# A change to a kernel

A Trainium2 kernel in raw Bass. Each change is traced through the code before it is run; then its result is given, and at the end why.

## The inputs

From the reference program:

~~~python
kernel_name = 'mk_prb_d1_jaxref_r8_6c5516'
~~~

The reference program's inputs, by name, type and shape:

~~~text
L0_attn_hidden_states: float32 [4, 1024, 128]
L0_attn_Wq: float32 [128, 128]
L0_attn_bq: float32 [128]
L0_attn_Wk: float32 [32, 128]
L0_attn_bk: float32 [32]
L0_attn_Wv: float32 [32, 128]
L0_attn_bv: float32 [32]
L0_attn_Wo: float32 [128, 128]
L0_attn_bo: float32 [128]
L0_ffn_w_gate: int32 [384, 128]
L0_ffn_w_up: int32 [384, 128]
L0_ffn_w_down: int32 [128, 384]
~~~

## The kernel

This version passes the check below. Parts that the changes do not touch are left out, as marked.

~~~python
from contextlib import ExitStack
import concourse.bass as bass
from concourse import mybir
F32 = mybir.dt.float32
BF16 = mybir.dt.bfloat16
I32 = mybir.dt.int32
ALU = mybir.AluOpType
ACT = mybir.ActivationFunctionType
AX = mybir.AxisListType
B, T, D = 4, 1024, 128
H, G = 16, 4
HD = D // H
KV = H // G
HID = 384
P = 128
W = 512
NT = T // P
NTT = B * NT
NG = B * KV
PARTS = 3
BLOCKS = ((0, 1), (0, 0), (0, 2), (1, 0), (1, 1), (2, 0))
MAX_ROW = len(BLOCKS) * HD
SCORE_ROW = MAX_ROW + PARTS
E_ROWS = 64
PAIRS = G // 2
NH = T // W
HT = NT // NH
STEPS = NH * NT
HW = W // 2
SLOTS = 2
HU = G * HT * 2
AU = NH * HU
PER = AU // STEPS
LEAD = 48
S_BANKS = 3
RING = 4
FIRST_RING = 3
SG = G * STEPS
CH = T * B // NG
CT = CH // P
FC = HID // P
VC = 32
SCALE = HD ** -0.5
DEQUANT = 1.0 / 127.0
EPS = 1e-5
C_S0, C_Q, C_K = 0, 2 * D, 4 * D
C_V = C_K + 2 * 32
C_O = C_V + 32
C_ALL = C_O + D
B_S0, B_S1, B_Q, B_V = 0, 2, 4, 6
Q_ROWS = P - HD * KV
PROJECTED = (1, 0, 2, 3)
assert len(PROJECTED) == B
PE_XN, PE_S1, PE_V, PE_VT, PE_Q = (3, 5, 7, 9), (11, 13, 15, 17), (19, 21), (23, 24), tuple(range(26, 42, 2))
NEG_BEHIND = HU + 1
MAX, GATE, UP, DOWN, NEG_T, CTX, STAGE, PROJ = "max", "gate", "up", "down", "neg_T", "ctx", "stage", "proj"
JOB_AT = {1: (GATE, 0), 2: (UP, 0), 3: (GATE, 1), 4: (UP, 1), 5: (NEG_T, 1), 6: (GATE, 2), 7: (UP, 2), 8: (CTX, 0),
          10: (DOWN, 0), 11: (DOWN, 1), 13: (NEG_T, 0), 16: (CTX, 1)}
MIDDLE = (GATE, UP, DOWN, PROJ)
OUTS = 2 * B
def output_steps(u):
    return {9: (STAGE, u), 12: (PROJ, 2 * u), 14: (PROJ, 2 * u + 1)}
OUT_AT = {KV * (b + 1) + 1 + h: output_steps(2 * b + h) for b in range(B - 1) for h in range(2)}
OUT_AT[NG - 1] = output_steps(OUTS - 2)
def ahead(jobs):
    return 2 if jobs and jobs[0][0] in MIDDLE else 3
def step_order(g, s):
    units = [(MAX, n) for n in range(PER * s + LEAD, PER * (s + 1) + LEAD) if g < NG - 1 or n < AU]
    jobs = [JOB_AT[s]] if s in JOB_AT and (g < NG - 1 or JOB_AT[s] != (NEG_T, 0)) else []
    jobs += [OUT_AT[g][s]] if g in OUT_AT and s in OUT_AT[g] else []
    n = ahead(jobs)
    return units[:n] + jobs + units[n:]
def group_order(g):
    if g < 0:
        return [(MAX, AU + LEAD + i) for i in range(PER)]
    order = [o for s in range(1, STEPS + (g < NG - 1)) for o in step_order(g, s)]
    if g == NG - 1:
        order += [JOB_AT[STEPS], (STAGE, OUTS - 1), (PROJ, 2 * OUTS - 2), (PROJ, 2 * OUTS - 1)]
    return order
def ring_slots(g):
    return sum(len(group_order(k)) for k in range(g))
def unit(a):
    h, r = divmod(a, AU // NH)
    return h, (1, 0, 3, 2)[r % G], r // (2 * G), r // G % 2
def score_bank(u):
    return u % S_BANKS if u < SG - 1 else 1
def score_before(u):
    return max(v for v in range(-SG, u) if score_bank(v % SG) == score_bank(u))
def attention_swiglu(nc, x, wf, wi, biases, bo, tables, identity, out):
    q_rows = nc.dram_tensor("q_rows", (NG, G, len(BLOCKS), HD, T), BF16, kind="Internal").ap()
    k_rows = nc.dram_tensor("k_rows", (NG, len(BLOCKS), HD, T), BF16, kind="Internal").ap()
    with ExitStack() as ctx:
        def sb(name, shape, dt=F32):
            return ctx.enter_context(nc.sbuf_tensor(name, shape, dt))
        def sem(name):
            return ctx.enter_context(nc.semaphore(name))
        def sems(name, n=2):
            return [sem(f"{name}{i}") for i in range(n)]
        ident = sb("ident", [P, P])
        ident16 = sb("ident16", [P, P], BF16)
# ... lines 101 to 108 left out
        ctx_all = sb("ctx_all", [P, NT, NG, G * HD])
# ... lines 110 to 114 left out
        kc = [sb(f"kc{i}", [P, T], BF16) for i in range(2)]
        probs = sb("probs", [P, SLOTS, G, W])
        acc_sb = sb("acc_sb", [P, NH, W])
# ... lines 118 to 127 left out
        rec = sb("rec", [P, NH, HT, G])
# ... lines 129 to 139 left out
                    for i in range(2))
        part = sb("part", [P, 2, PARTS, T], BF16)
        v_T = sb("v_T", [P, T])
        raw = [sb("raw0", [P, 2, T])[:, :, :],
               xn[:, 0:2, :, :].rearrange("p n t d -> p n (t d)"),
               xn[:, 2:4, :, :].rearrange("p n t d -> p n (t d)"), sb("raw", [P, 2, T])[:, :, :]]
        ctx_T = v_T
        acc_ps = ctx.enter_context(nc.psum_tensor("acc_ps", [P, W], F32))
        banks = ctx.enter_context(nc.psum_tensor("banks", [P, S_BANKS + RING, W], F32))
        s_ps = banks[:, 0:4, :].rearrange("p (n h) w -> p n h w", n=2)
        xnt_banks = (banks[:, 0, :], acc_ps[:, :])
        def bank(slot):
            return banks[:, S_BANKS + (slot + PER) % RING, :]
        def first_bank(slot):
            return banks[:, 4 + (slot - LEAD - 1) % FIRST_RING, :]
        def first_slot(a):
            return a + (a > NEG_BEHIND)
        x_in = sems("x_in", B)
        w_in = sem("w_in")
        const_in = sem("const_in")
        ffn_in = sem("ffn_in")
        ones_set = sem("ones_set")
        ones_done = sem("ones_done")
        stat = sem("stat")
        sd_done = sem("sd_done")
# ... lines 165 to 197 left out
        max_done = sem("max_done")
# ... lines 199 to 204 left out
        exp_done = sem("exp_done")
        pv_done = sem("pv_done")
        acc_copied = sem("acc_copied")
        ffn_up = sem("ffn_up")
        gu_done = sem("gu_done")
        gated_done = sem("gated_done")
        hid_done = sem("hid_done")
        ffn_down = sem("ffn_down")
        y_done = sem("y_done")
        ctx_ps = sem("ctx_ps")
        rec_done = sem("rec_done")
        normed = sem("normed")
        ctx_T_ps = sem("ctx_T_ps")
        ctx_T_done = sem("ctx_T_done")
        o_ps = sem("o_ps")
        o_done = sem("o_done")
        out_stored = sem("out_stored")
        NEG = 4
        NEG_ROWS = PARTS * PAIRS * HT
        Q_STEPS = 7
        DMAS = 16 * 2 * 2
        DMAS_C = 16 * 2 * (NH + 1)
        BLOCK_DMAS = 16 * len(BLOCKS)
        block = ctx.enter_context(nc.Block())
        def context_half(g, h):
            return ctx_all[:, h * HT:(h + 1) * HT, g, :].rearrange("p t (j d) -> p t j d", j=G)
        def normalise(eng, ops, b, done, halves=1):
            for t in range(NT):
                n = b * NT + t
                last = ops.tensor_scalar(xn[:, b, t, :], y_all[:, n, :], rstd[:, n:n + 1], shift[:, n:n + 1],
                                         ALU.mult, ALU.add)
                if (t + 1) % (NT // halves) == 0:
                    last.then_inc(done, 1)
        HALF = [slice(h * W, (h + 1) * W) for h in range(2)]
        @block.sync
        def _(sp):
            for b in range(B):
                sp.dma_start(y_all[:, b * NT:(b + 1) * NT, :],
                             x[b].rearrange("(t p) d -> p t d", p=P)).then_inc(x_in[b], 16)
            def load_k(g, k_buf, loaded):
                for e in range(2):
                    sp.dma_start(k_buf[e * E_ROWS:e * E_ROWS + MAX_ROW, :],
                                 k_rows[g].rearrange("b d t -> (b d) t")).then_inc(loaded, 16)
            def load_q(g, q_buf, loaded):
                for e in range(2):
                    heads = q_rows[g].rearrange("(a e) b d t -> e (b d) a t", e=2)[e]
                    rows = slice(e * E_ROWS, e * E_ROWS + MAX_ROW)
                    if q_buf in qa:
                        sp.dma_start(q_buf[rows, :, :], heads).then_inc(loaded, 16)
                    else:
                        for h in range(NH):
                            sp.dma_start(q_buf[rows, h, :, :], heads[:, :, h * W:(h + 1) * W]).then_inc(loaded, 16)
            def load_parts(g, q_buf, k_buf, loaded):
                load_k(g, k_buf, loaded)
                load_q(g, q_buf, loaded)
            def load_neg(g, h, par):
                sp.wait_ge(neg_T_done, NH * g + h + 1)
                for e in range(2):
                    rows = qc[par][e * E_ROWS + MAX_ROW:e * E_ROWS + SCORE_ROW, h, :, :]
                    sp.dma_start(rows.rearrange("n a c -> n (a c)"),
                                 neg_max_T[e * NEG_ROWS:(e + 1) * NEG_ROWS, :]).then_inc(neg_loaded, 16)
            def store_k(g, rows, slot, n, stored):
                for i, (c, _) in enumerate(BLOCKS):
                    if c == n:
                        sp.dma_start(k_rows[g, i, :, :], part[rows, slot, n, :]).then_inc(stored, 16)
            def store_q(g, rows, slot, n, stored):
                for i, (_, c) in enumerate(BLOCKS):
                    if c == n:
                        sp.dma_start(q_rows[g, :, i, :, :].rearrange("g j d t -> (g j) d t"),
                                     part[rows, slot, n, :]).then_inc(stored, 16)
            ready = (part_hi, part_mid, part_lo)
            for n in range(PARTS):
# ... lines 277 to 289 left out
            def group(g, par, left):
                if left > 1:
                    sp.wait_ge(pv_done, STEPS * g + SLOTS)
                    load_parts(g + 1, qc[1 - par], kc[1 - par], qc_loaded[1 - par])
                load_neg(g, 1, par)
                if g == 0:
                    sp.wait_ge(q_step, Q_STEPS)
                    for n in range(PARTS):
                        store_k(slice(KV, NG), slice(P - Q_ROWS, P), 1, n, k_stored[1])
                        store_q(slice(KV - 1, KV), slice(0, P - Q_ROWS), 1, n, q_stored_too[1])
                if g == 1:
                    sp.wait_ge(k_stored[1], BLOCK_DMAS)
                    sp.wait_ge(q_stored_too[1], BLOCK_DMAS)
                if left > 2:
                    sp.wait_ge(a_ready, AU * (g + 1))
                    load_parts(g + 2, qa[par], ka[par], qa_loaded[par])
                if left > 1:
                    load_neg(g + 1, 0, 1 - par)
            for g in range(NG):
                group(g, g % 2, min(3, NG - g))
            for u in range(2 * OUTS):
                sp.wait_ge(o_done, u + 1)
                sp.dma_start(out[u // 4, (u % 4) * HW:(u % 4 + 1) * HW, :].rearrange("(t p) d -> p t d", p=P),
                             y_all[:, u * HT // 2:(u + 1) * HT // 2, :]).then_inc(out_stored, 16)
            sp.wait_ge(out_stored, 16 * 2 * OUTS)
        @block.gpsimd
        def _(pool):
            for i in range(2):
                for e in range(2):
                    nc.gpsimd.memset(kc[i][e * E_ROWS + 32:(e + 1) * E_ROWS, :], 1.0).then_inc(ones_set, 1)
            pool.wait_ge(ones_set, 4)
            pool.sem_inc(q_stored, 1)
# ... lines 322 to 354 left out
            def by_e(tile):
                return tile.rearrange("p (e c) -> p e c", e=2)
# ... lines 357 to 373 left out
            def copy_v(g, par):
                nc.gpsimd.tensor_copy(v_grp[par][:, :, 0:HD], v_all[:, :, g, :]).then_inc(v_grp_done, 1)
# ... lines 376 to 387 left out
            def later(b):
                split_later(b)
                for i, (_, n) in enumerate(BLOCKS):
                    pool.dma_start(q_rows[b * KV:(b + 1) * KV, :, i, :, :].rearrange("g j d t -> (g j) d t"),
                                   part[:, (b + 1) % 2, n, :]).then_inc(q_dma, 16)
                pool.wait_ge(q_dma, BLOCK_DMAS * b)
                pool.sem_inc(q_stored, 2)
            def hidden(g, c):
                n = FC * g + c
                if c == 0:
                    pool.wait_ge(ffn_down, CT * (g + 1))
                pool.wait_ge(gu_done, 3 * (n + 1))
                nc.gpsimd.tensor_tensor(gated[:, c, :], gu[:, c, 0:CH], gu[:, c, CH:2 * CH],
                                        ALU.mult).then_inc(gated_done, 1)
                pool.wait_ge(gated_done, 2 * n + 1)
                nc.gpsimd.tensor_tensor(th[:, c, :], th[:, c, :], gated[:, c, :], ALU.mult).then_inc(gated_done, 1)
                pool.wait_ge(gated_done, 2 * n + 2)
                nc.gpsimd.tensor_tensor(hid[:, c, :], th[:, c, :], gated[:, c, :], ALU.add).then_inc(hid_done, 1)
            def group(g, par):
                split_max(g, 1)
                for c in range(FC):
                    hidden(g, c)
                if g + 1 < NG:
                    split_max(g + 1, 0)
                if g + 1 < B:
                    later(g + 1)
                if g + 2 < NG:
                    pool.wait_ge(pv_done, STEPS * (g + 1) + SLOTS)
                    copy_v(g + 2, par)
            for g in range(NG):
                group(g, g % 2)
        @block.scalar
        def _(act):
            act.dma_start(ident[:, :], identity).then_inc(w_in, 16)
            act.dma_start(wf_sb[:, :], wf).then_inc(w_in, 16)
            act.dma_start(bias_sb[:, :], biases).then_inc(const_in, 16)
            act.dma_start(rope[:, :, :], tables).then_inc(const_in, 16)
            act.dma_start(bo_sb[:, :], bo.partition_broadcast(P)).then_inc(const_in, 16)
            act.dma_start(wi_sb[:, :], wi).then_inc(ffn_in, 16)
            act.sem_inc(exp_done, G)
            def root(tiles, n):
                act.wait_ge(stat, n)
                nc.scalar.activation(sd[:, tiles], ve[:, tiles], ACT.Sqrt).then_inc(sd_done, 1)
            def copy_xn_T(b):
                for h in range(2):
                    act.wait_ge(xnt_ps, 2 * b + h + 1)
                    nc.scalar.activation(xn_T[:, b * T + h * W:b * T + (h + 1) * W], xnt_banks[h],
                                         ACT.Copy).then_inc(xnt_done, 1)
            def split_high(h):
                act.wait_ge(rope_sum, h + 1)
                nc.scalar.activation(part[:, 0, 0, HALF[h]], rot[:, HALF[h]], ACT.Copy).then_inc(part_hi, 1)
            def split_mid(h):
                act.wait_ge(part_res, h + 1)
                nc.scalar.activation(part[:, 0, 1, HALF[h]], res[:, HALF[h]], ACT.Copy).then_inc(part_mid, 1)
            def copy_later(i, n):
                col = (B_Q if i else B_S1) + n
                act.wait_ge(q_ps, 2 * PROJECTED.index(i) + n + 1)
                nc.scalar.activation(raw[i][:, n, :], s_ps[:, n, :, :].rearrange("p a c -> p (a c)"), ACT.Identity,
                                     bias=bias_sb[:, col:col + 1]).then_inc(raw_done, 1)
            def copy_neg(g, h, ps):
                act.wait_ge(neg_T_ps, NH * g + h + 1)
                nc.scalar.activation(neg_max_T[:, :], ps.bitcast(BF16)[0:PARTS * G * HT, 0:P],
                                     ACT.Copy, scale=-1.0).then_inc(neg_T_done, 1)
            def copy_ctx_T(u, ps):
                if u > 1:
                    act.wait_ge(o_ps, 2 * (u - 1))
                act.wait_ge(ctx_T_ps, u + 1)
                nc.scalar.activation(ctx_T[:, (u % 2) * W:(u % 2 + 1) * W], ps, ACT.Copy).then_inc(ctx_T_done, 1)
            def exps(g, s, heads):
                for j in heads:
                    if j == 0:
                        act.wait_ge(pv_done, STEPS * g + s + 1)
                    act.wait_ge(scores_ready, SG * g + G * s + j + 1)
                    nc.scalar.activation(probs[:, s % SLOTS, j, :], banks[:, score_bank(G * s + j), :], ACT.Exp,
                                         scale=SCALE).then_inc(exp_done, 1)
            root(slice(0, NT), 2 * NT + 1)
            copy_xn_T(0)
            root(slice(NT, 2 * NT), 4 * NT + 2)
            split_high(0)
            split_high(1)
            split_mid(0)
            split_mid(1)
            copy_xn_T(1)
            act.wait_ge(const_in, 48)
            copy_later(1, 0)
            root(slice(2 * NT, NTT), 2 * NTT + 3)
            nc.scalar.preload_act_table(ACT.Exp)
            copy_later(1, 1)
            act.wait_ge(rstd_done, 3)
            for t in range(NT):
                n = (B - 1) * NT + t
                last = nc.scalar.activation(xn[:, B - 1, t, :], y_all[:, n, :], ACT.Identity,
                                            bias=shift[:, n:n + 1], scale=rstd[:, n:n + 1])
            last.then_inc(xn_done_act, 1)
            for b in range(2, B):
                copy_xn_T(b)
            for n in range(2):
                copy_later(0, n)
            act.wait_ge(vt_ps, 1)
            nc.scalar.activation(v_T[:, :], s_ps[:, 0, :, :], ACT.Identity,
                                 bias=bias_sb[:, B_V:B_V + 1]).then_inc(vt_done, 1)
            act.wait_ge(v_ps, 1)
            nc.scalar.activation(v_all[:, :, :, :], s_ps[:, 1, :, :], ACT.Copy).then_inc(v_done, 1)
            for i in PROJECTED[2:]:
                for n in range(2):
                    if (i, n) == (PROJECTED[-1], 0):
                        copy_neg(0, 0, first_bank(NEG_BEHIND + 1))
                    copy_later(i, n)
            act.wait_ge(rope_sum, 2)
            exps(0, 0, range(G))
            def group(g, left):
                slot = ring_slots(g)
                for s in range(1, STEPS + (left > 1)):
                    after = (g + (s + 1) // STEPS, (s + 1) % STEPS)
                    more = s + 1 < STEPS or left > 1
                    todo = step_order(g, s)
                    n_ahead = ahead([o for o in todo if o[0] != MAX])
                    if more:
                        exps(*after, range(n_ahead))
                    for kind, n in todo:
                        if kind == GATE:
                            act.wait_ge(hid_done, FC * g + n + 1)
                            act.wait_ge(ffn_up, 2 * (FC * g + n) + 1)
                            nc.scalar.activation(th[:, n, :], bank(slot)[:, 0:CH], ACT.Tanh,
                                                 scale=0.5).then_inc(gu_done, 1)
                            nc.scalar.activation(gu[:, n, 0:CH], bank(slot)[:, 0:CH], ACT.Copy).then_inc(gu_done, 1)
                        if kind == UP:
                            act.wait_ge(ffn_up, 2 * (FC * g + n) + 2)
                            nc.scalar.activation(gu[:, n, CH:2 * CH], bank(slot)[:, 0:CH],
                                                 ACT.Copy).then_inc(gu_done, 1)
                        if kind == NEG_T:
                            copy_neg(g + 1 - n, n, bank(slot))
                        if kind == STAGE:
                            copy_ctx_T(n, bank(slot))
                        slot += 1
                    if more:
                        exps(*after, range(n_ahead, G))
                    if s % NT == NT - 1:
                        act.wait_ge(pv_done, STEPS * g + s + 1 + SLOTS)
                        nc.scalar.activation(acc_sb[:, s // NT, :], acc_ps[:, :], ACT.Copy).then_inc(acc_copied, 1)
                if left == 1:
                    copy_ctx_T(OUTS - 1, bank(slot + 1))
            exps(0, 1, range(G))
            for g in range(NG):
                group(g, min(3, NG - g))
        @block.vector
        def _(dve):
            dve.sem_inc(normed, 1)
            dve.sem_inc(acc_copied, 1)
            for i in range(2):
                nc.vector.memset(v_grp[i][:, :, :], 0.0)
            nc.vector.memset(neg_max[:, :, :, :], 0.0)
            nc.vector.memset(nought[:, :], 0.0)
            dve.drain()
            for i in range(2):
                nc.vector.memset(v_grp[i][:, :, HD:HD + 1], 1.0).then_inc(ones_done, 1)
            def moments(b, before):
                dve.wait_ge(x_in[b], 16)
                for n in range(b * NT, (b + 1) * NT):
                    nc.vector.bn_stats(stats[:, n, :], y_all[:, n, :]).then_inc(stat, 1)
                dve.wait_ge(stat, before + NT)
                for n in range(b * NT, (b + 1) * NT):
                    nc.vector.bn_aggr(mv[:, n, :], stats[:, n, :]).then_inc(stat, 1)
            def add_eps(tiles, before):
                dve.wait_ge(stat, before)
                nc.vector.tensor_scalar(ve[:, tiles], mv[:, tiles, 1], EPS, None, ALU.add).then_inc(stat, 1)
            def root(tiles, i):
                n = 5 * i
                dve.wait_ge(sd_done, i + 1)
                nc.vector.reciprocal(rc[:, tiles], sd[:, tiles]).then_inc(newton, 1)
                dve.wait_ge(newton, n + 1)
                nc.vector.tensor_tensor(nw[:, tiles], ve[:, tiles], rc[:, tiles], ALU.mult).then_inc(newton, 1)
                dve.wait_ge(newton, n + 2)
                nc.vector.tensor_tensor(nw[:, tiles], nw[:, tiles], rc[:, tiles], ALU.mult).then_inc(newton, 1)
                dve.wait_ge(newton, n + 3)
                nc.vector.tensor_scalar(nw[:, tiles], nw[:, tiles], -0.5, 1.5, ALU.mult, ALU.add).then_inc(newton, 1)
                dve.wait_ge(newton, n + 4)
                nc.vector.tensor_tensor(rstd[:, tiles], nw[:, tiles], rc[:, tiles], ALU.mult).then_inc(newton, 1)
                dve.wait_ge(newton, n + 5)
                nc.vector.scalar_tensor_tensor(shift[:, tiles], mv[:, tiles, 0], -1.0, rstd[:, tiles], ALU.mult,
                                               ALU.mult).then_inc(rstd_done, 1)
            def rotate(h, n):
                dve.wait_ge(proj_ps, 2 * h + n + 1)
                nc.vector.scalar_tensor_tensor((t1, t2)[n][:, HALF[h]], s_ps[:, n, h, :],
                                               bias_sb[:, B_S0 + n:B_S0 + n + 1], rope[:, n, HALF[h]], ALU.add,
                                               ALU.mult).then_inc(rope_mul, 1)
            moments(0, 0)
            add_eps(slice(0, NT), 2 * NT)
# ... lines 576 to 601 left out
            root(slice(2 * NT, NTT), 2)
            nc.vector.tensor_copy(ident16[:, :], ident[:, :]).then_inc(id_done, 1)
            dve.wait_ge(ffn_in, 16)
            for n, scale in ((slice(0, 2 * HID), DEQUANT), (slice(2 * HID, 3 * HID), 0.5 * DEQUANT)):
                nc.vector.tensor_scalar(w_ffn[:, n], wi_sb[:, n], scale, None, ALU.mult).then_inc(w_done, 1)
            def reduce_max(g, a, ps):
                dve.wait_ge(a_ready, AU * g + a + 1)
                h, j, t, k = unit(a % AU)
                col = (j % 2 * PAIRS + j // 2) * HT + t
                nc.vector.tensor_reduce(out=mx[:, h, col, k:k + 1], in_=ps, op=ALU.max,
                                        axis=AX.X).then_inc(max_done, 1)
            def max_rows(g, h):
                dve.wait_ge(max_done, HU * (NH * g + h + 1))
                nc.vector.tensor_tensor(row_max[:, h, :], mx[:, h, :, 0], mx[:, h, :, 1],
                                        ALU.max).then_inc(row_done, 1)
            def maximum(g, a, ps):
                reduce_max(g, a, ps)
                if (a + 1) % HU == 0:
                    half = (a + 1) // HU - 1
                    dve.wait_ge(neg_step, NEG * (NH * g + half - 1))
                    max_rows(g + half // NH, half % NH)
            def split_first(step):
# ... lines 624 to 645 left out
            def add_ffn(g, t, ps):
                dve.wait_ge(bo_added, B)
                dve.wait_ge(ffn_down, CT * (g + 1) + t + 1)
                chunk = y_all[:, CT * g + t, :]
                nc.vector.tensor_tensor(chunk, chunk, ps[:, 0:D], ALU.add).then_inc(y_done, 1)
            def normalise_context(g, h, ps):
                ps = ps.rearrange("p (t j c) -> p t j c", t=HT, j=G)
                dve.wait_ge(ctx_ps, NH * g + h + 1)
                nc.vector.reciprocal(rec[:, h, :, :], ps[:, :, :, HD]).then_inc(rec_done, 1)
                dve.wait_ge(rec_done, NH * g + h + 1)
                nc.vector.tensor_tensor(context_half(g, h), ps[:, :, :, 0:HD],
                                        rec[:, h, :, :].unsqueeze(3).to_broadcast([P, HT, G, HD]),
                                        ALU.mult).then_inc(normed, 1)
            def add_attention(u, ps):
                dve.wait_ge(o_ps, u + 1)
                piece = y_all[:, u * HT // 2:(u + 1) * HT // 2, :]
                nc.vector.tensor_tensor(piece, piece, ps[:, 0:HW].rearrange("p (t d) -> p t d", d=D),
                                        ALU.add).then_inc(o_done, 1)
            def job(g, slot, kind, n):
                ps = bank(slot)
                if kind == DOWN:
                    add_ffn(g, n, ps)
                elif kind == CTX:
                    normalise_context(g, n, ps)
                elif kind == PROJ:
                    add_attention(n, ps)
            def group(g, order):
                for slot, (kind, n) in enumerate(order, ring_slots(g)):
                    if kind == MAX:
                        maximum(g, n, bank(slot))
                    else:
                        job(g, slot, kind, n)
            for i in range(PER):
                maximum(0, LEAD + i, bank(i - PER))
            for g in range(NG):
                group(g, group_order(g))
        @block.tensor
        def _(pe):
# ... lines 684 to 686 left out
            def transpose_xn(b, h):
# ... lines 688 to 699 left out
                for t in range(HT):
                    last = nc.tensor.transpose(xnt_banks[h][:, t * P:(t + 1) * P], xn[:, b, h * HT + t, :],
                                               ident[:, :])
                last.then_inc(xnt_ps, 1)
            def project(c, b, n, h):
                return nc.tensor.matmul(s_ps[:, n, h, :], wf_sb[:, c + n * D:c + (n + 1) * D],
                                        xn_T[:, b * T + h * W:b * T + (h + 1) * W], start=True, stop=True)
            def project_tiles(n, h, columns):
                for b, c in enumerate(columns):
                    last = nc.tensor.matmul(s_ps[32 * b:32 * b + 32, n, h, :], wf_sb[:, c:c + 32],
                                            xn_T[:, b * T + h * W:b * T + (h + 1) * W], start=True, stop=True)
                return last
# ... lines 712 to 720 left out
            for n in range(2):
                pe.wait_ge(rope_mul, 3 + n)
                for h in range(2):
                    last = project(C_Q, 1, n, h)
                last.then_inc(q_ps, 1)
            def max_unit(par, a, ps):
                h, j, t, k = unit(a)
                t += h * HT
                rows = slice(j % 2 * E_ROWS, j % 2 * E_ROWS + MAX_ROW)
                nc.tensor.matmul(ps, qa[par][rows, j // 2, t * P:(t + 1) * P],
                                 ka[par][rows, k * W:(k + 1) * W], start=True, stop=True).then_inc(a_ready, 1)
            def transpose_neg(g, h, ps):
                pe.wait_ge(neg_step, NEG * (NH * g + h + 1))
                nc.tensor.transpose(ps.bitcast(BF16)[0:4 * NEG_ROWS, 0:P],
                                    neg_max[:, :, :, :].rearrange("p e n c -> p (e n c)"), ident16[:, :])\
                    .then_inc(neg_T_ps, 1)
            def scores(g, par, s, j):
                kt, h = s % NT, s // NT
                u = G * s + j
                if kt == 0 and j == 0:
                    pe.wait_ge(neg_loaded, (NH * g + h + 1) * 2 * 16)
                pe.wait_ge(exp_done, SG * g + score_before(u) + 1 + G)
                rows = slice(j % 2 * E_ROWS, j % 2 * E_ROWS + SCORE_ROW)
                nc.tensor.matmul(banks[:, score_bank(u), :], kc[par][rows, kt * P:(kt + 1) * P],
                                 qc[par][rows, h, j // 2, :], start=True, stop=True).then_inc(scores_ready, 1)
            pe.wait_ge(qa_loaded[0], DMAS)
            for a in range(LEAD):
                if a >= FIRST_RING:
                    pe.wait_ge(max_done, a + 1 - FIRST_RING + (NEG_BEHIND < a <= NEG_BEHIND + FIRST_RING))
                if a == NEG_BEHIND + FIRST_RING:
                    pe.wait_ge(neg_T_done, 1)
                max_unit(0, a, first_bank(first_slot(a)))
                if a in PE_XN:
                    transpose_xn(2 + PE_XN.index(a) // 2, PE_XN.index(a) % 2)
                if a in PE_S1:
                    n, h = divmod(PE_S1.index(a), 2)
# ... lines 757 to 760 left out
                    if h == 1:
                        last.then_inc(q_ps, 1)
                if a in PE_V:
                    h = PE_V.index(a)
# ... lines 765 to 767 left out
                    if h == 1:
                        last.then_inc(vt_ps, 1)
                if a in PE_VT:
                    h = PE_VT.index(a)
# ... lines 772 to 777 left out
                    if h == 1:
                        last.then_inc(v_ps, 1)
                if a in PE_Q:
                    b, n, h = 2 + PE_Q.index(a) // 4, PE_Q.index(a) // 2 % 2, PE_Q.index(a) % 2
# ... lines 782 to 787 left out
                    if h == 1:
                        last.then_inc(q_ps, 1)
                if a == NEG_BEHIND:
                    pe.wait_ge(id_done, 1)
                    pe.wait_ge(max_done, a - 1)
                    transpose_neg(0, 0, first_bank(NEG_BEHIND + 1))
            pe.wait_ge(raw_done, 2 * B)
# ... lines 795 to 798 left out
            def weigh(g, par, s):
                kt, h = s % NT, s // NT
                if s == 0:
                    pe.wait_ge(v_grp_done, g + 1)
                if kt == 0:
                    pe.wait_ge(acc_copied, NH * g + h + 1)
                pe.wait_ge(exp_done, SG * g + G * (s + 1) + G)
                for j in range(G):
                    last = nc.tensor.matmul(acc_ps[VC * j:VC * (j + 1), :], v_grp[par][:, kt, :],
                                            probs[:, s % SLOTS, j, :], start=(kt == 0), stop=(kt == NT - 1))
                last.then_inc(pv_done, 1)
            def ffn_in(g, n, c, ps):
                nc.tensor.matmul(ps[:, 0:CH], w_ffn[:, n * HID + c * P:n * HID + (c + 1) * P],
                                 xn_T[:, g * CH:(g + 1) * CH], start=True, stop=True).then_inc(ffn_up, 1)
            def ffn_down_proj(g, t, ps):
                pe.wait_ge(hid_done, FC * (g + 2))
                for c in range(FC):
                    last = nc.tensor.matmul(ps[:, 0:D], hid[:, c, t * P:(t + 1) * P],
                                            w_ffn[:, 2 * HID + c * D:2 * HID + (c + 1) * D],
                                            start=(c == 0), stop=(c == FC - 1))
                last.then_inc(ffn_down, 1)
            def transpose_context(g, h, ps):
                pe.wait_ge(acc_copied, NH * g + h + 2)
                for t in range(HT):
                    last = nc.tensor.transpose(ps[:, t * P:(t + 1) * P], acc_sb[:, h, t * P:(t + 1) * P],
                                               ident[:, :])
                last.then_inc(ctx_ps, 1)
            def transpose_stage(u, ps):
                b, h = u // 2, u % 2
                pe.wait_ge(normed, NH * (KV * b + KV - 1) + h + 2)
                for t in range(HT):
                    last = nc.tensor.transpose(ps[:, t * P:(t + 1) * P],
                                               ctx_all[:, h * HT + t, b * KV:(b + 1) * KV, :]
                                               .rearrange("p g c -> p (g c)"), ident[:, :])
                last.then_inc(ctx_T_ps, 1)
            def project_out(u, ps):
                pe.wait_ge(ctx_T_done, u // 2 + 1)
                for t in range(HT // 2):
                    c = u % 4 * HW + t * P
                    last = nc.tensor.matmul(ps[:, t * D:(t + 1) * D], ctx_T[:, c:c + P], wf_sb[:, C_O:C_O + D],
                                            start=True, stop=True)
                last.then_inc(o_ps, 1)
            def bank_left(g, kind, n):
                if kind == MAX:
                    pe.wait_ge(max_done, AU * g + n + 1)
                elif kind == GATE:
                    pe.wait_ge(gu_done, 3 * (FC * g + n) + 2)
                elif kind == UP:
                    pe.wait_ge(gu_done, 3 * (FC * g + n) + 3)
                elif kind == DOWN:
                    pe.wait_ge(y_done, CT * g + n + 1)
                elif kind == NEG_T:
                    pe.wait_ge(neg_T_done, NH * g + NH * (1 - n) + n + 1)
                elif kind == CTX:
                    pe.wait_ge(normed, NH * g + n + 2)
                elif kind == STAGE:
                    pe.wait_ge(ctx_T_done, n + 1)
                elif kind == PROJ:
                    pe.wait_ge(o_done, n + 1)
            def take(g, par, slot, order, before):
                if slot >= RING:
                    bank_left(g, *order[slot - RING])
                else:
                    bank_left(g - 1, *before[slot - RING])
                kind, n = order[slot]
                ps = bank(ring_slots(g) + slot)
                if kind == MAX:
                    max_unit(par if n < AU else 1 - par, n % AU, ps)
                elif kind == GATE:
                    ffn_in(g, 0, n, ps)
                elif kind == UP:
                    ffn_in(g, 1, n, ps)
                elif kind == DOWN:
                    ffn_down_proj(g, n, ps)
                elif kind == NEG_T:
                    transpose_neg(g + 1 - n, n, ps)
                elif kind == CTX:
                    transpose_context(g, n, ps)
                elif kind == STAGE:
                    transpose_stage(n, ps)
                elif kind == PROJ:
                    project_out(n, ps)
            def next_scores(g, pair, par, s, j):
                s += 1
                if s == STEPS and j == 0:
                    if par == 0:
                        pe.wait_ge(qc_loaded[1], (pair + 1) * DMAS_C)
                    else:
                        pe.wait_ge(qc_loaded[0], (pair + 2) * DMAS_C)
                scores(g + s // STEPS, par if s < STEPS else 1 - par, s % STEPS, j)
            def group(g, pair, par, left):
                order, before = group_order(g), group_order(g - 1)
                slot = 0
                for s in range(1, STEPS + (left > 1)):
                    if PER * s + LEAD == AU and left > 1:
                        if par == 0:
                            pe.wait_ge(qa_loaded[1], (pair + 1) * DMAS)
                        else:
                            pe.wait_ge(qa_loaded[0], (pair + 2) * DMAS)
                    if PER * (s + 1) + LEAD == AU and left > 2:
                        pe.wait_ge(q_stored, pair + 1)
                    todo = step_order(g, s)
                    units = [o for o in todo if o[0] == MAX]
                    more = s + 1 < STEPS or left > 1
                    jobs_at = ahead([o for o in todo if o[0] != MAX]) if units else G - 2
                    for j in range(G):
                        if j == jobs_at:
                            for _ in range(len(todo) - len(units)):
                                take(g, par, slot, order, before)
                                slot += 1
                        if units:
                            take(g, par, slot, order, before)
                            slot += 1
                        if more:
                            next_scores(g, pair, par, s, j)
                    weigh(g + s // STEPS, par if s < STEPS else 1 - par, s % STEPS)
                for slot in range(slot, len(order)):
                    take(g, par, slot, order, before)
            for i in range(PER):
                if i > 0:
                    pe.wait_ge(max_done, LEAD + i - FIRST_RING)
                if i == PER - 1:
                    weigh(0, 0, 0)
# ... lines 922 to 925 left out
_INS = ["x", "wf", "wi", "biases", "bo", "tables", "identity"]
def kernel(**inputs):
# ... lines 928 to 943 left out
    biases = np.stack([np.concatenate([q[:Q_ROWS], k]) for q, k in zip(b_q, b_k)]
                      + [np.concatenate([q[Q_ROWS:]] + [k] * (B - 1)) for q, k in zip(b_q, b_k)]
                      + b_q + [np.tile(bv, B)], axis=1)
    freq = (np.float32(1.0) / np.float32(10000.0) ** (np.arange(0, HD, 2, dtype=np.float32) / np.float32(HD)))
    angle = np.arange(T, dtype=np.float32)[None, :] * freq.astype(np.float32)[:, None]
    cos = np.tile(np.cos(angle), (P // len(freq), 1))
    sin = np.tile(np.concatenate([-np.sin(angle), np.sin(angle)], axis=0), (P // HD, 1))
# ... lines 951 to 957 left out
    aps = [nc.dram_tensor(n, v.shape, mybir.dt.from_np(v.dtype), kind="ExternalInput").ap() for n, v in arrays.items()]
    out = nc.dram_tensor("out_0", (B, T, D), F32, kind="ExternalOutput").ap()
# ... lines 960 to 963 left out
~~~

## The check

Each version is built for the chip and then run in the instruction-level simulator with its race detector on. The run must end, and the outputs must be finite and agree with the reference within bounds. A version can fail by a data race, a semaphore race, a deadlock, NaN or inf, wrong values, a read of memory that it has not written, or a refusal by the build. The simulator fills memory that was never written with NaN and refuses most reads of bytes that still belong to an earlier tile.

## Change 1, to the kernel above

~~~diff
--- before.py
+++ after.py
@@ -54,6 +54,7 @@
 PE_XN, PE_S1, PE_V, PE_VT, PE_Q = (3, 5, 7, 9), (11, 13, 15, 17), (19, 21), (23, 24), tuple(range(26, 42, 2))
 NEG_BEHIND = HU + 1
 MAX, GATE, UP, DOWN, NEG_T, CTX, STAGE, PROJ = "max", "gate", "up", "down", "neg_T", "ctx", "stage", "proj"
+CTX_END, STAGE_END = "ctx_end", "stage_end"
 JOB_AT = {1: (GATE, 0), 2: (UP, 0), 3: (GATE, 1), 4: (UP, 1), 5: (NEG_T, 1), 6: (GATE, 2), 7: (UP, 2), 8: (CTX, 0),
           10: (DOWN, 0), 11: (DOWN, 1), 13: (NEG_T, 0), 16: (CTX, 1)}
 MIDDLE = (GATE, UP, DOWN, PROJ)
@@ -75,17 +76,30 @@
         return [(MAX, AU + LEAD + i) for i in range(PER)]
     order = [o for s in range(1, STEPS + (g < NG - 1)) for o in step_order(g, s)]
     if g == NG - 1:
-        order += [JOB_AT[STEPS], (STAGE, OUTS - 1), (PROJ, 2 * OUTS - 2), (PROJ, 2 * OUTS - 1)]
+        order += [(CTX_END, 0), (CTX_END, 1), (STAGE_END, 0), (STAGE_END, 1), (PROJ, 2 * OUTS - 2), (PROJ, 2 * OUTS - 1)]
     return order
 def ring_slots(g):
     return sum(len(group_order(k)) for k in range(g))
 def unit(a):
     h, r = divmod(a, AU // NH)
     return h, (1, 0, 3, 2)[r % G], r // (2 * G), r // G % 2
-def score_bank(u):
+LAST = (AU - LEAD) // PER - 1
+TAIL_U = G * (LAST + 2)
+def ring_bank(slot):
+    tail = ring_slots(NG - 1) + sum(len(step_order(NG - 1, s)) for s in range(1, LAST + 1))
+    return S_BANKS + ((slot if slot < tail else tail + (slot - tail) % 2) + PER) % RING
+def slot_before(g, slot):
+    base = ring_slots(g)
+    return max(v for v in range(slot - RING, slot) if ring_bank(base + v) == ring_bank(base + slot))
+def score_bank(g, u):
+    if g == NG - 1 and u >= TAIL_U:
+        n = ring_slots(g) + sum(len(step_order(g, s)) for s in range(1, LAST + 1))
+        return (TAIL_U % S_BANKS, ring_bank(n - 2), ring_bank(n - 1), (TAIL_U + 1) % S_BANKS,
+                (TAIL_U + 2) % S_BANKS)[(u - TAIL_U) % (S_BANKS + 2)]
     return u % S_BANKS if u < SG - 1 else 1
-def score_before(u):
-    return max(v for v in range(-SG, u) if score_bank(v % SG) == score_bank(u))
+def score_before(g, u):
+    return max((v for v in range(-SG, u) if score_bank(g + v // SG, v % SG) == score_bank(g, u)
+                and u - v <= S_BANKS + 2), default=None)
 def attention_swiglu(nc, x, wf, wi, biases, bo, tables, identity, out):
     q_rows = nc.dram_tensor("q_rows", (NG, G, len(BLOCKS), HD, T), BF16, kind="Internal").ap()
     k_rows = nc.dram_tensor("k_rows", (NG, len(BLOCKS), HD, T), BF16, kind="Internal").ap()
@@ -149,7 +163,7 @@
         s_ps = banks[:, 0:4, :].rearrange("p (n h) w -> p n h w", n=2)
         xnt_banks = (banks[:, 0, :], acc_ps[:, :])
         def bank(slot):
-            return banks[:, S_BANKS + (slot + PER) % RING, :]
+            return banks[:, ring_bank(slot), :]
         def first_bank(slot):
             return banks[:, 4 + (slot - LEAD - 1) % FIRST_RING, :]
         def first_slot(a):
@@ -219,6 +233,13 @@
         o_ps = sem("o_ps")
         o_done = sem("o_done")
         out_stored = sem("out_stored")
+        end_copied = sem("end_copied")
+        end_copied_too = sem("end_copied_too")
+        end_ps = sem("end_ps")
+        end_rec = sem("end_rec")
+        end_normed = sem("end_normed")
+        end_T_ps = sem("end_T_ps")
+        end_T_done = sem("end_T_done")
         NEG = 4
         NEG_ROWS = PARTS * PAIRS * HT
         Q_STEPS = 7
@@ -236,6 +257,8 @@
                 if (t + 1) % (NT // halves) == 0:
                     last.then_inc(done, 1)
         HALF = [slice(h * W, (h + 1) * W) for h in range(2)]
+        END = [slice(i * HW, (i + 1) * HW) for i in range(2)]
+        END_T = HT // 2
         @block.sync
         def _(sp):
             for b in range(B):
@@ -458,7 +481,7 @@
                     if j == 0:
                         act.wait_ge(pv_done, STEPS * g + s + 1)
                     act.wait_ge(scores_ready, SG * g + G * s + j + 1)
-                    nc.scalar.activation(probs[:, s % SLOTS, j, :], banks[:, score_bank(G * s + j), :], ACT.Exp,
+                    nc.scalar.activation(probs[:, s % SLOTS, j, :], banks[:, score_bank(g, G * s + j), :], ACT.Exp,
                                          scale=SCALE).then_inc(exp_done, 1)
             root(slice(0, NT), 2 * NT + 1)
             copy_xn_T(0)
@@ -524,9 +547,17 @@
                         exps(*after, range(n_ahead, G))
                     if s % NT == NT - 1:
                         act.wait_ge(pv_done, STEPS * g + s + 1 + SLOTS)
-                        nc.scalar.activation(acc_sb[:, s // NT, :], acc_ps[:, :], ACT.Copy).then_inc(acc_copied, 1)
+                        if more:
+                            nc.scalar.activation(acc_sb[:, s // NT, :], acc_ps[:, :], ACT.Copy).then_inc(acc_copied, 1)
+                        else:
+                            nc.scalar.activation(acc_sb[:, s // NT, END[0]], acc_ps[:, END[0]],
+                                                 ACT.Copy).then_inc(end_copied, 1)
                 if left == 1:
-                    copy_ctx_T(OUTS - 1, bank(slot + 1))
+                    act.wait_ge(o_ps, 2 * (OUTS - 2))
+                    for i in range(2):
+                        act.wait_ge(end_T_ps, i + 1)
+                        nc.scalar.activation(ctx_T[:, W + i * HW:W + (i + 1) * HW], bank(slot + 2 + i)[:, 0:HW],
+                                             ACT.Copy).then_inc(end_T_done, 1)
             exps(0, 1, range(G))
             for g in range(NG):
                 group(g, min(3, NG - g))
@@ -656,6 +687,18 @@
                 nc.vector.tensor_tensor(context_half(g, h), ps[:, :, :, 0:HD],
                                         rec[:, h, :, :].unsqueeze(3).to_broadcast([P, HT, G, HD]),
                                         ALU.mult).then_inc(normed, 1)
+            def copy_end():
+                dve.wait_ge(pv_done, STEPS * NG + SLOTS)
+                nc.vector.tensor_copy(acc_sb[:, NH - 1, END[1]], acc_ps[:, END[1]]).then_inc(end_copied_too, 1)
+            def normalise_end(i, ps):
+                ps = ps[:, 0:HW].rearrange("p (t j c) -> p t j c", t=END_T, j=G)
+                tiles = slice(i * END_T, (i + 1) * END_T)
+                dve.wait_ge(end_ps, i + 1)
+                nc.vector.reciprocal(rec[:, NH - 1, tiles, :], ps[:, :, :, HD]).then_inc(end_rec, 1)
+                dve.wait_ge(end_rec, i + 1)
+                nc.vector.tensor_tensor(context_half(NG - 1, NH - 1)[:, tiles, :, :], ps[:, :, :, 0:HD],
+                                        rec[:, NH - 1, tiles, :].unsqueeze(3).to_broadcast([P, END_T, G, HD]),
+                                        ALU.mult).then_inc(end_normed, 1)
             def add_attention(u, ps):
                 dve.wait_ge(o_ps, u + 1)
                 piece = y_all[:, u * HT // 2:(u + 1) * HT // 2, :]
@@ -667,6 +710,10 @@
                     add_ffn(g, n, ps)
                 elif kind == CTX:
                     normalise_context(g, n, ps)
+                elif kind == CTX_END:
+                    if n == 0:
+                        copy_end()
+                    normalise_end(n, ps)
                 elif kind == PROJ:
                     add_attention(n, ps)
             def group(g, order):
@@ -739,9 +786,12 @@
                 u = G * s + j
                 if kt == 0 and j == 0:
                     pe.wait_ge(neg_loaded, (NH * g + h + 1) * 2 * 16)
-                pe.wait_ge(exp_done, SG * g + score_before(u) + 1 + G)
+                if score_before(g, u) is None:
+                    pe.wait_ge(max_done, AU * g + AU - 1 + u - TAIL_U - 1)
+                else:
+                    pe.wait_ge(exp_done, SG * g + score_before(g, u) + 1 + G)
                 rows = slice(j % 2 * E_ROWS, j % 2 * E_ROWS + SCORE_ROW)
-                nc.tensor.matmul(banks[:, score_bank(u), :], kc[par][rows, kt * P:(kt + 1) * P],
+                nc.tensor.matmul(banks[:, score_bank(g, u), :], kc[par][rows, kt * P:(kt + 1) * P],
                                  qc[par][rows, h, j // 2, :], start=True, stop=True).then_inc(scores_ready, 1)
             pe.wait_ge(qa_loaded[0], DMAS)
             for a in range(LEAD):
@@ -831,8 +881,27 @@
                                                ctx_all[:, h * HT + t, b * KV:(b + 1) * KV, :]
                                                .rearrange("p g c -> p (g c)"), ident[:, :])
                 last.then_inc(ctx_T_ps, 1)
+            def transpose_end(i, ps):
+                if i == 0:
+                    pe.wait_ge(end_copied, 1)
+                else:
+                    pe.wait_ge(end_copied_too, 1)
+                for t in range(END_T):
+                    c = i * HW + t * P
+                    last = nc.tensor.transpose(ps[:, t * P:(t + 1) * P], acc_sb[:, NH - 1, c:c + P], ident[:, :])
+                last.then_inc(end_ps, 1)
+            def stage_end(i, ps):
+                pe.wait_ge(end_normed, i + 1)
+                for t in range(END_T):
+                    last = nc.tensor.transpose(ps[:, t * P:(t + 1) * P],
+                                               ctx_all[:, NT - HT + i * END_T + t, NG - KV:NG, :]
+                                               .rearrange("p g c -> p (g c)"), ident[:, :])
+                last.then_inc(end_T_ps, 1)
             def project_out(u, ps):
-                pe.wait_ge(ctx_T_done, u // 2 + 1)
+                if u < 2 * OUTS - 2:
+                    pe.wait_ge(ctx_T_done, u // 2 + 1)
+                else:
+                    pe.wait_ge(end_T_done, u % 2 + 1)
                 for t in range(HT // 2):
                     c = u % 4 * HW + t * P
                     last = nc.tensor.matmul(ps[:, t * D:(t + 1) * D], ctx_T[:, c:c + P], wf_sb[:, C_O:C_O + D],
@@ -851,15 +920,20 @@
                     pe.wait_ge(neg_T_done, NH * g + NH * (1 - n) + n + 1)
                 elif kind == CTX:
                     pe.wait_ge(normed, NH * g + n + 2)
+                elif kind == CTX_END:
+                    pe.wait_ge(end_normed, n + 1)
+                elif kind == STAGE_END:
+                    pe.wait_ge(end_T_done, n + 1)
                 elif kind == STAGE:
                     pe.wait_ge(ctx_T_done, n + 1)
                 elif kind == PROJ:
                     pe.wait_ge(o_done, n + 1)
             def take(g, par, slot, order, before):
-                if slot >= RING:
-                    bank_left(g, *order[slot - RING])
+                last = slot_before(g, slot)
+                if last >= 0:
+                    bank_left(g, *order[last])
                 else:
-                    bank_left(g - 1, *before[slot - RING])
+                    bank_left(g - 1, *before[last])
                 kind, n = order[slot]
                 ps = bank(ring_slots(g) + slot)
                 if kind == MAX:
@@ -874,6 +948,10 @@
                     transpose_neg(g + 1 - n, n, ps)
                 elif kind == CTX:
                     transpose_context(g, n, ps)
+                elif kind == CTX_END:
+                    transpose_end(n, ps)
+                elif kind == STAGE_END:
+                    stage_end(n, ps)
                 elif kind == STAGE:
                     transpose_stage(n, ps)
                 elif kind == PROJ:
~~~

### Trace

1. Hunks in order.
- New kinds `CTX_END`, `STAGE_END`.
- `group_order(NG-1)` tail becomes two CTX_END, two STAGE_END, two PROJ.
- New `LAST`, `TAIL_U`, `ring_bank`, `slot_before`; `score_bank` and `score_before` take `g`; the last group rotates scores over five banks.
- `bank(slot)` goes through `ring_bank`.
- Seven new semaphores `end_*`; slices `END`, `END_T`.
- ACT: `exps` uses the new `score_bank`; the last copy of `acc_ps` covers `END[0]` only and increments `end_copied`; two copies into `ctx_T[:, W:]` from `bank(slot + 2 + i)`.
- DVE: `copy_end` reads `acc_ps[:, END[1]]`; `normalise_end`; the CTX_END job.
- PE: `scores` wait and bank; `transpose_end`, `stage_end`; `project_out` waits `end_T_done`; `bank_left` gets the two new kinds and `take` uses `slot_before`.

2. Constants. NT=8, NH=2, HT=4, STEPS=16, G=4, KV=4, NG=16, SG=64, HU=32, AU=64, PER=4, HW=256, END_T=2, OUTS=8. LAST=(64-48)//4-1=3. TAIL_U=4*5=20. `END[0]`=0:256, `END[1]`=256:512. `acc_ps` is `[P, W]` F32, 512×4 = 2048 bytes per partition, one bank.

The lines after `weigh(0, 0, 0)`, the early waits and any initial increments of `pv_done` are left out; nothing below rests on them beyond the counts the printed waits imply.

3. Ring in groups 0 to 14. For `slot < tail`, `ring_bank` equals the old formula, and `slot_before` finds only `slot - RING` in `range(slot - RING, slot)`. These groups are unchanged. `score_before(g, u)` now caps the distance at 5. Old rotation: u%3, with u=63 on bank 1. For u=63 the last bank-1 user is 61. For u=0, v=-1 is bank 1, -2 (62) bank 2, -3 (61) bank 1, -4 (60) bank 0, distance 4. For u=1, v=-1. For u=2, v=-2. All within 5, so no `None` arises. For g=0, `score_bank(-1, ...)` takes the ordinary branch.

4. Ring in group 15. Units n=4s+48.. with n<64: s=1 has 52–55, s=2 56–59, s=3 60–63, s=4 none. Each of steps 1–3 has one job, so 15 slots and tail = base+15. Step 3 order with `ahead`=2: MAX60, MAX61, GATE1, MAX62, MAX63 in local slots 10–14. From local slot 15 the ring alternates between the banks of 15 and 16, which are those of 11 and 12. For slot 15, `slot_before` gives 11 (MAX61); for 16 it gives 12 (GATE1); for 17, among 13–16, it gives 15. From there it is slot-2, never empty. The freed banks are those of slots 13 and 14, `ring_bank(n-2)` and `ring_bank(n-1)`.

5. Tail scores. Order for (u-20)%5: bank 2, slot-13 bank, slot-14 bank, bank 0, bank 1. u=20: predecessor 17, bank 2. u=21: none, so wait `max_done >= 960+63+21-20-1 = 1023`. `bank_left` for MAX62 waits `AU*g+n+1` = 960+63 = 1023, which agrees. u=22 waits 1024 = MAX63. u=23: bank 0, predecessor 18, distance 5. u=24: bank 1, predecessor 19. From u=25 the predecessor is u-5. u=63 has index 43%5=3, bank 0, predecessor 58. Scores of u=20–23 are issued in loop s=4, after all MAX matmuls, and DVE's reductions of MAX62/63 depend only on `a_ready`. ACT uses the same `score_bank`, so writer and reader name the same bank. No cycle here.

6. Two-slot ring, suspicion of deadlock. Local slots: 15 UP1 (s4), 16 NEG_T1 (s5), 17 GATE2, 18 UP2, 19 CTX0 (s8), 20 STAGE6 (s9), 21 DOWN0, 22 DOWN1, 23 PROJ12 (s12), 24 PROJ13 (s14); step 13 has no job in this group. GATE2 waits for ACT's UP1 copy in ACT step 4, which needs exps of step 5 heads 0–1, issued by PE in loop s=4. UP2 waits `neg_T_done` from ACT step 5. CTX0 waits the GATE2 copies from ACT step 6. DOWN0 waits `normed` of CTX0, DOWN1 waits `ctx_T_done` 7 from ACT step 9, PROJ12 waits `y_done` of DOWN0, PROJ13 that of DOWN1. Each awaited consumer sits two PE steps back or more and needs only PE work already issued, so the chain is acyclic.

7. The end slots: 25 CTX_END0, 26 CTX_END1, 27 STAGE_END0, 28 STAGE_END1, 29–30 PROJ14/15. On ACT `slot` ends at base+25, so `bank(slot + 2 + i)` is slots 27 and 28, matching. Slot 27 waits `end_normed` 1, slot 29 `end_T_done` 1. DVE order is add_attention(13), `copy_end`, `normalise_end(0)`, `normalise_end(1)`, PROJ14, PROJ15; PE's slot 25 waits `o_done` 13 and slot 26 `o_done` 14, both earlier on DVE. Indices: `ps[:, 0:256]` as t=2, j=4 gives c=32=VC; `stage_end` reads tiles 4+2i+t and groups 12:16; `project_out(14)` reads `ctx_T` columns 512:768, `project_out(15)` 768:1024, written by copies 0 and 1. `act.wait_ge(o_ps, 12)` covers the earlier readers PROJ10/11 of that half. No semaphore awaits the dropped last counts of `acc_copied`, `ctx_ps`, `normed` or `ctx_T_done`: `transpose_stage(6)` needs `normed` 32, met by CTX0 of group 15 (1 + 31).

8. The split copy of `acc_ps`. Can ACT and DVE read the bank together? ACT at g=15, s=15: `act.wait_ge(pv_done, STEPS * g + s + 1 + SLOTS)` = 240+16+2 = 258, then reads `acc_ps[:, 0:256]` on all 128 partitions. DVE: `dve.wait_ge(pv_done, STEPS * NG + SLOTS)` = 256+2 = 258, then reads `acc_ps[:, 256:512]` on all 128 partitions. Both are released by the one increment of the last `weigh`. Is either ordered behind the other? ACT's preceding work is the exps of step 15, done before that `weigh`; it does not wait on `end_copied_too`. DVE's preceding work is add_attention(13), released by PROJ13 in PE step 14; `copy_end` has no wait on `end_copied`. The first DVE wait that follows ACT's copy is `end_ps`, after `copy_end`. So both engines sit waiting on the same value and start in the same bank and the same four quadrants. The Trainium skill, "PSUM — Partial Sum Buffer", states that any two different engines on one bank × quadrant collide, a ScalarE read against a VectorE read included, and also at disjoint columns; only different quadrants or banks run clean. The two column halves share the bank, so this is an unordered bank conflict.

9. Remaining accesses. `copy_end` overwrites `acc_sb[:, 1, 256:512]`, last read by `transpose_context(14, 1)` on PE, which DVE awaited through `ctx_ps`. `reciprocal` into `rec[:, 1]` follows the multiply of group 14 on DVE with many semaphore-linked operations between. DVE reads of slots 25/26 and ACT reads of 27/28 share banks, but PE's wait on `end_normed` before `stage_end` and ACT's wait on `end_T_ps` order them. Operands are legal: one PSUM input per DVE instruction, fp32 throughout, and `copy_end` writes SBUF. Seven more semaphores fit, and no memory is added.

10. Weighing. The ring, the five-bank score rotation and the end counts close in steps 3–7 and 9. The one open fault is step 8: ScalarE and VectorE read the two halves of the single `acc_ps` bank after the same `pv_done` value of 258, with no semaphore between them, on every schedule. The forecast is a PSUM bank conflict reported as a data race at the end of the last group; a pass would need the detector to overlook read against read at disjoint columns.

Verdict before the run: it fails with a data race (chance of passing: 14 in 100).

### Result

The version failed with a data race.

~~~text
PsumBankConflict: PSUM bank conflict (core 0): Activation READ(acc_ps) and the earlier DVE READ(acc_ps) both use PSUM bank 0, partitions 0-31, and nothing orders them: the earlier instruction is DVE instruction #1281 and engine Activation is only synchronized with DVE instructions through #1278.
Prior Instruction I-6534 : DVE TensorCopy wait:S[pv_done]>=258 out=[dt.float32@acc_sb_set+768:[[1024, 128], [1, 256]]] in=[dt.float32@acc_ps_set+256:[[512, 128], [1, 256]]]  update:S[end_copied_too]++1
Current Instruction I-3962 : ACT Activation wait:S[pv_done]>=258 out=[dt.float32@acc_sb_set+512:[[1024, 128], [1, 256]]] in=[dt.float32@acc_ps_set:[[512, 128], [1, 256]], 0, 1, 0] func=ActivationFunctionType.Copy  update:S[end_copied]++1
~~~

## Trying a fix

Step 8 found this: DVE's I-6534 in `copy_end` and ACT's I-3962 both wait only for pv_done 258, then read acc_ps in bank 0; ACT is synchronized through DVE #1278, not #1281. `copy_end` must follow `end_copied`, which keeps the split copy.

~~~diff
--- before.py
+++ after.py
@@ -690,4 +690,5 @@
             def copy_end():
                 dve.wait_ge(pv_done, STEPS * NG + SLOTS)
+                dve.wait_ge(end_copied, 1)
                 nc.vector.tensor_copy(acc_sb[:, NH - 1, END[1]], acc_ps[:, END[1]]).then_inc(end_copied_too, 1)
             def normalise_end(i, ps):
~~~

ACT raises `end_copied` once, when its read of `acc_ps` completes, so DVE's read of the bank follows it. ACT's copy waits for `pv_done` only and for nothing after `copy_end`, so no cycle arises. PE's own wait on `end_copied` is unaffected. The remaining risk is a later fault in the end slots that the first report hid; their recounted waits and bank orders agree, which makes a pass likely. Chance of passing: 91 in 100.

The patched version passed the check.

The pass confirms that `dve.wait_ge(end_copied, 1)` closes the conflict; it also bears on the end slots, which ran without a second report. The patched version was not run on a chip. The wait cures the fault and adds no more order than one shared bank needs. It gives up the overlap of the two reads of `acc_ps`, while the split between ACT and DVE stays. The rule asks for one order or the other, so `copy_end` need not be the later read: by the code, a wait on `end_copied_too` before ACT's copy would close the conflict too, and without a cycle. That order was not run.

## Why change 1 failed

The deciding rule comes from the Trainium skill, "PSUM — Partial Sum Buffer": two engines on one bank × quadrant collide, read against read and at disjoint columns included. Before the change ACT alone made this copy, as one read of `acc_ps[:, :]`, so no second engine read the bank there.

A chip would be harmed too when the two reads overlap: that page reports `PSUM_COLLISION`, status 1004, and mostly wrong data for colliding readers. Not run on a chip.

The trace in hindsight. The forecast was right, and by the real cause. Step 8 decided it and holds. Step 2 named the left-out lines and initial `pv_done` increments; the printed waits made them unnecessary. The doubt in step 10, whether read against read at disjoint columns is caught, is settled: it is. The patched version keeps the two-slot ring, the five-bank score rotation and all the `end_*` counts, so its simulator pass agrees with steps 3 to 7 and 9. The trace named no second fault, and the run showed none.

To carry over. When a copy out of PSUM is split between ScalarE and VectorE by columns, check whether both parts lie in one 2 KiB bank and the same quadrants. If they do and nothing orders one read after the other, as when both wait only on the producer's semaphore, the two reads conflict.
